# A change to a kernel

A Trainium2 kernel in raw Bass. Each change is traced through the code before it is run; then its result is given, and at the end why.

## The inputs

From the reference program:

~~~python
kernel_name = 'mk_decoder_preln_d1_seqx_r4_b667c4'
~~~

The reference program's inputs, by name, type and shape:

~~~text
x: float32 [4, 512, 256]
ctx_1024: float32 [4, 1601, 256]
L0_attn_Wz_f: float32 [256, 256]
L0_attn_bz_f: float32 [256]
L0_attn_Wh_f: float32 [256, 256]
L0_attn_bh_f: float32 [256]
L0_attn_Wz_b: float32 [256, 256]
L0_attn_bz_b: float32 [256]
L0_attn_Wh_b: float32 [256, 256]
L0_attn_bh_b: float32 [256]
L0_attn_W_out: float32 [512, 256]
L0_attn_b_out: float32 [256]
L0_xattn_Wq: float32 [256, 256]
L0_xattn_Wk: float32 [256, 256]
L0_xattn_Wv: float32 [256, 256]
L0_ffn_Wq: float32 [256, 512]
L0_ffn_bq: float32 [512]
L0_ffn_bn_gamma: float32 [64]
L0_ffn_bn_beta: float32 [64]
L0_ffn_sub_key0: float32 [32, 32]
L0_ffn_sub_key1: float32 [32, 32]
L0_ffn_expert_down: float32 [256, 256]
L0_ffn_expert_up: float32 [256, 256]
~~~

## The kernel

This version passes the check below. Parts that the changes do not touch are left out, as marked.

~~~python
import itertools
import concourse.bass as bass
from concourse import mybir
from contextlib import ExitStack
F32 = mybir.dt.float32
F32R = mybir.dt.float32r
ALU = mybir.AluOpType
ACT = mybir.ActivationFunctionType
AX = mybir.AxisListType
P = 128
BATCH, SEQ, D = 4, 512, 256
TOKENS = BATCH * SEQ
TPB = SEQ // P
TILES = TOKENS // P
DC = D // P
CTX = 1601
CT = -(-CTX // P)
CLAST = CTX - (CT - 1) * P
CPAD = CTX + CTX % 2
PIECES = DC * -(-CTX // SEQ) + (CT - 1) // 2 + 1
RAW = 4
LN_EPS = BN_EPS = 1e-5
NORM_EPS = 1e-12
HEADS, QD = 8, 64
HALF = QD // 2
KEYS, TOPK, EXPERTS = 32, 4, 256
QC = HEADS * QD // P
FIRSTS = EXPERTS // KEYS
EVICTED = 2
ATT_SCALE = float(D) ** -0.5
class Stage:
    def __init__(self, nc, ctx, name):
        self.nc, self.ctx, self.name = nc, ctx, name
    def sb(self, name, shape, dt=F32):
        return self.ctx.enter_context(self.nc.sbuf_tensor(f"{self.name}_{name}", shape, dt))
    def ps(self, name, shape, dt=F32):
        return self.ctx.enter_context(self.nc.psum_tensor(f"{self.name}_{name}", shape, dt))
    def sem(self, name):
        return self.ctx.enter_context(self.nc.semaphore(f"{self.name}_{name}"))
# ... lines 40 to 54 left out
def split_products(pe, out, pairs):
    n = len(pairs)
    for i, ((lh, ll), (rh, rl)) in enumerate(pairs):
        pe.matmul(out, lh, rh, start=(i == 0), stop=False)
        pe.matmul(out, lh, rl, start=False, stop=False)
        last = pe.matmul(out, ll, rh, start=False, stop=(i == n - 1))
    return last
def rstd_tail(dve, link, ve, root, y, t, u, rstd):
    link(dve.reciprocal(y, root))
    link(dve.tensor_tensor(t, y, y, ALU.mult))
    link(dve.scalar_tensor_tensor(out=u, in0=t, scalar=-0.5, in1=ve, op0=ALU.mult, op1=ALU.mult))
    return dve.scalar_tensor_tensor(out=rstd, in0=u, scalar=1.5, in1=y, op0=ALU.add, op1=ALU.mult)
def stage_gru(nc, keep, d):
# ... lines 68 to 70 left out
    with ExitStack() as ctx:
        st = Stage(nc, ctx, "gru")
        LEFT = keep["moments_left"]
        ZB = 3
# ... lines 75 to 98 left out
        GATES = ("Wz_f", "Wh_f", "Wz_b", "Wh_b")
        def last_bank(t):
            return pO[:, t, 0] if t < 2 else pT[:, t - 2, 0:D]
# ... lines 102 to 122 left out
        FIRST = 6
        UNITS = 2 * DC
        def pieces_at(n):
            left = BATCH * UNITS - FIRST
            return range(PIECES * (n - FIRST) // left, PIECES * (n + 1 - FIRST) // left) if n >= FIRST else range(0)
# ... lines 128 to 130 left out
                def x_tile(eng, t):
                    eng.dma_start(x_all[:, t], d["x"][0, t * P:(t + 1) * P, :]).then_inc(ld_x0[t], 16)
                def gate(eng, m):
                    eng.dma_start(w[:, m], d[GATES[m]].rearrange("(k p) n -> p k n", p=P)).then_inc(ld_w[m], 16)
# ... lines 135 to 158 left out
                def inverse_roots(ready, a, e):
                    pool.wait_ge(ve_ready, ready)
                    pool.tensor_tensor(rstd[:, a:e], ve[:, a:e], mhalf[:].broadcast_to([P, e - a]), ALU.pow)\
                        .then_inc(root_ready, 1)
# ... lines 163 to 206 left out
                def high(b):
                    act.wait_ge(xT_mm, b)
                    if b >= 2:
                        act.wait_ge(proj_mm, 2 * UNITS * (b - 1))
                    for k in range(DC):
                        last = act.activation(xTh[:, b % 2, k], pT[:, k], ACT.Copy)
                    last.then_inc(xTh_ready, 1)
# ... lines 214 to 258 left out
                def link(ins):
                    chained[0] += 1
                    ins.then_inc(dve_chain, 1)
                    dve.wait_ge(dve_chain, chained[0])
                def moments(tiles, out, stat):
                    for t in tiles:
                        last = dve.bn_stats(stat[:, t], x_all[:, t])
                    link(last)
                    for t in tiles:
                        last = dve.bn_aggr(out[:, t], stat[:, t])
                    link(last)
# ... lines 270 to 281 left out
                def low(b):
                    dve.wait_ge(xTh_ready, b)
                    if b >= 2:
                        dve.wait_ge(proj_mm, 2 * UNITS * (b - 1))
                    for k in range(DC):
                        last = dve.tensor_tensor(xTl[:, b % 2, k], pT[:, k], xTh[:, b % 2, k].bitcast(F32),
                                                 ALU.subtract)
                    last.then_inc(xTl_ready, 1)
                def weight_low(m):
                    dve.wait_ge(wh_ready, m + 1)
                    dve.tensor_tensor(wl[:, m], w[:, m], wh[:, m].bitcast(F32), ALU.subtract).then_inc(wl_dve, 1)
                def variances(b):
                    dve.wait_ge(ld_x[b], 16)
                    moments(range(b * TPB, (b + 1) * TPB), mv1, stats)
                    dve.tensor_scalar(ve[:, b * TPB:(b + 1) * TPB], mv1[:, b * TPB:(b + 1) * TPB, 1], LN_EPS, None,
                                      ALU.add).then_inc(ve_ready, 1)
# ... lines 298 to 320 left out
                def scan(b, u):
                    n = b * UNITS + u
                    dve.wait_ge(zg_ready, n + 1)
                    dve.wait_ge(gates, 3 * n + 2)
                    if b >= 2 and u == 0:
                        dve.wait_ge(out_mm, TPB * (b - 1))
                    keepg, add = c[:, n % ZB], z[:, n % ZB]
                    if u >= DC:
                        keepg, add = c[:, n % ZB, ::-1], z[:, n % ZB, ::-1]
                    dve.tensor_tensor_scan(hT[:, b % 2, u], keepg, add, 0.0, ALU.mult, ALU.add).then_inc(h_ready, 1)
# ... lines 331 to 399 left out
                def attention_weights():
                    pe.wait_ge(ld_wa, 32)
                    for ch in range(DC):
                        for k in range(DC):
                            last = pe.matmul(pO[:, 0, ch], wa[:, 0, k, ch * P:(ch + 1) * P], wa[:, 1, k],
                                             start=(k == 0), stop=(k == DC - 1))
                    last.then_inc(prep_mm, 1)
                def first_transposes():
                    for t in range(TPB):
                        pe.wait_ge(xn0_ready, t + 1)
                        for k in range(DC):
                            mm = pe.transpose(pT[:, k, t * P:(t + 1) * P], xn[:, 0, t, k * P:(k + 1) * P], ident[:])
                            if t == TPB - 1:
                                mm.then_inc(x0T_mm, 1)
# ... lines 414 to 426 left out
                def transposes(b):
                    pe.wait_ge(xn_ready, b)
                    if b == 1:
                        pe.wait_ge(x0Tl_ready, DC)
                    else:
                        pe.wait_ge(xTl_ready, b - 1)
                    for k in range(DC):
                        for t in range(TPB):
                            last = pe.transpose(pT[:, k, t * P:(t + 1) * P], xn[:, b % 2, t, k * P:(k + 1) * P],
                                                ident[:])
                    last.then_inc(xT_mm, 1)
# ... lines 438 to 450 left out
                    def add(k, t):
                        pe.wait_ge(h_ready, UNITS * b + k + 1)
                        return pe.matmul(last_bank(t), hT[:, b % 2, k, t * P:(t + 1) * P], wout[:, k],
                                         start=(k == 0), stop=(k == 2 * DC - 1))
# ... lines 455 to 507 left out
def stage_attention(nc, keep, d):
# ... lines 509 to 512 left out
    KB = -(-CPAD // SEQ)
    WIDE = -(-CPAD // (2 * KB)) * 2
    SPANS = [(a, min(a + WIDE, CPAD)) for a in range(0, CPAD, WIDE)]
    RING = 3
    GROUPS = [range(i, min(i + 4, CT)) for i in range(0, CT, 4)]
    NG = len(GROUPS)
    ORDER = "V P0 P1 E O P2 S A0 P3 A1 A2 A3"
    def at_tile(g):
# ... lines 521 to 531 left out
        if g == TILES:
            out.insert(out.index(("P", TILES - 1, 3)), ("X", BATCH, 0))
            out.insert(out.index(("A", TILES - 1, 1)), ("X", BATCH, 1))
        if g == TILES + 1:
            v, o, s = out
            out = [("F", 0, 0), v, ("F", 0, 1), ("X", BATCH + 1, 0), o, ("X", BATCH + 1, 1), s, ("F", 0, 2), ("F", 0, 3)]
        return out
    BESIDE = ("P0", "P2", "P3")
    EARLY = {"V0": 3, "P0": 3}
    def between_scores(g, j):
        return [it for it in SLOTS[g] if g < TILES and EARLY.get(f"{it[0]}{it[2]}") == j]
    LOWS = {"V0": 3, "P0": 3}
    def lows(g, j):
        return [it for it in SLOTS[g] if g < TILES and LOWS.get(f"{it[0]}{it[2]}") == j]
    def early(g):
        return [it for j in range(KB) for it in between_scores(g, j)]
    SLOTS = [at_tile(g) for g in range(TILES + 2)]
# ... lines 549 to 551 left out
    with ExitStack() as ctx:
# ... lines 553 to 587 left out
        def pieces_at(g):
            b, q = g // TPB, -(-PIECES // TPB)
            if b + 1 >= BATCH:
                n = PIECES * (BATCH - 1) + g - TPB * (BATCH - 1)
                return range(n, min(n + 1, len(pieces)))
            return range(b * PIECES + min(q * (g % TPB), PIECES), b * PIECES + min(q * (g % TPB + 1), PIECES))
        def wait_context(eng, i):
            b, n = i // PIECES + 1, i % PIECES
            if 2 <= b < BATCH:
                if n < DC * -(-CTX // SEQ):
                    eng.wait_ge(score_mm, KB * TPB * (b - 1))
                else:
                    eng.wait_ge(value_mm, NG * TPB * (b - 1))
        def half(it, which, n):
# ... lines 602 to 607 left out
            if kind == "P":
                rows = CLAST if GROUPS[i][-1] == CT - 1 else P
                m = len(GROUPS[i])
                return pT[which][0:rows, GROUPS[i][0]:GROUPS[i][0] + m], \
                    bank[0:rows, 0:m * P].rearrange("p (t n) -> p t n", n=P)
            return vT[which][:, a % 2], bank[:, 0:DC * P].rearrange("p (t n) -> p t n", n=P)
        def wait_overwrite(eng, it):
            kind, a, i = it
            if kind == "X" and a == BATCH + 1:
                eng.wait_ge(score_mm, KB * TPB * (BATCH - 1))
            elif kind == "X" and a >= 2:
                eng.wait_ge(bank_full, place[("Q", a - 1, DC - 1)] + 1)
            elif kind == "Q" and a >= 2:
                eng.wait_ge(score_mm, KB * TPB * (a - 1))
            elif kind == "P" and a >= 1:
                eng.wait_ge(value_mm, NG * (a - 1) + i + 1)
            elif kind == "V" and a >= 2:
                eng.wait_ge(bank_full, place[("O", a - 2, 0)] + 1)
        with nc.Block() as block:
# ... lines 627 to 645 left out
                def roots(n, a, e):
                    pool.wait_ge(ve_ready, n)
                    pool.tensor_tensor(rstd[:, a:e], ve[:, a:e], mhalf[:].broadcast_to([P, e - a]), ALU.pow)\
                        .then_inc(root_ready, 1)
                roots(1, TPB, 2 * TPB)
                def new_roots(b):
                    a, e = b * TPB, (b + 1) * TPB
                    pool.wait_ge(ve3_ready, b + 1)
                    pool.tensor_tensor(rstd3[:, a:e], ve3[:, a:e], mhalf[:].broadcast_to([P, TPB]), ALU.pow)\
                        .then_inc(root3_ready, 1)
# ... lines 656 to 668 left out
            def _(act):
                def high(it):
                    n = place[it]
                    act.wait_ge(bank_full, n + 1)
                    wait_overwrite(act, it)
                    to, bank = half(it, 0, n)
                    act.activation(to, bank, ACT.Copy).then_inc(bank_high, 1)
                def values(g):
                    act.wait_ge(value_mm, NG * (g + 1))
                    act.wait_ge(rinv_ready, g + 1)
                    if g >= 2:
                        act.wait_ge(bank_full, place[("V", g - 2, 0)] + 1)
                    act.activation(val[:, g % 2], pA[:, 0:D], ACT.Copy, scale=rinv[:, g % 2:g % 2 + 1])\
                        .then_inc(val_ready, 1)
                def piece_high(i):
                    act.wait_ge(ld_piece[i % RAW], 16 * (i // RAW + 1))
                    wait_context(act, i)
                    _, raw, hi, _ = pieces[i]
                    act.activation(hi, raw(i % RAW), ACT.Copy).then_inc(piece_hi, 1)
                def query(j):
                    if j == 0:
                        act.wait_ge(ld_bq, 16)
                        act.wait_ge(piece_lo, len(pieces))
                    if j < EVICTED:
                        act.wait_ge(query_mm, j + 1)
                        act.activation(keep["raw"][:, j], pS[:, j], ACT.Identity, bias=bq[:, j:j + 1]).then_inc(query_read, 1)
# ... lines 695 to 722 left out
                def note(ins):
                    ins.then_inc(dve_chain, 1)
                    chained[0] += 1
                    return chained[0]
                def link(ins):
                    dve.wait_ge(dve_chain, note(ins))
# ... lines 729 to 741 left out
                def low(it):
                    n = place[it]
                    dve.wait_ge(bank_high, halved[it] + 1)
                    wait_overwrite(dve, it)
                    to, bank = half(it, 1, n)
                    dve.tensor_tensor(to, bank, half(it, 0, n)[0].bitcast(F32), ALU.subtract).then_inc(bank_free, 1)
                def output(g):
                    n = place[("O", g, 0)]
                    dve.wait_ge(bank_full, n + 1)
                    dve.tensor_tensor(x_all[:, g], pR[:, n % RING, 0:D], x_all[:, g], ALU.add).then_inc(bank_free, 1)
                def new_moments(g):
                    dve.wait_ge(bank_free, place[("O", g, 0)] + 1)
                    link(dve.bn_stats(stats[:, g], x_all[:, g]))
                    dve.bn_aggr(mv3[:, g], stats[:, g]).then_inc(x3_ready, 1)
# ... lines 756 to 769 left out
                def left_moments():
                    left = range(keep["moments_left"] * TPB, TILES)
                    for t in left:
                        last = dve.bn_stats(stats[:, t], x_all[:, t])
                    link(last)
                    for t in left:
                        last = dve.bn_aggr(mv2[:, t], stats[:, t])
                    link(last)
                    dve.tensor_scalar(ve[:, 2 * TPB:], mv2[:, 2 * TPB:, 1], LN_EPS, None, ALU.add).then_inc(ve_ready, 1)
# ... lines 779 to 783 left out
                        dve.wait_ge(exp_ready, 2 * g)
                        if g >= 3:
                            dve.wait_ge(val_ready, g - 2)
                        link(dve.tensor_tensor(rowsum[:, h:h + 1], part[:, h, 0:1], part[:, h, 1:2], ALU.add))
                        dve.reciprocal(rinv[:, (g - 1) % 2:(g - 1) % 2 + 1], rowsum[:, (g - 1) % 2:(g - 1) % 2 + 1])\
                            .then_inc(rinv_ready, 1)
                    if g < TILES:
                        row_max(g)
                    if g == 0:
                        left_moments()
                    for it in SLOTS[g]:
                        if it[0] == "O":
                            output(it[1])
                        elif it[0] == "S":
                            new_moments(it[1])
                        elif it[0] not in "AEF" and it not in [i for j in range(KB + 1) for i in lows(g, j)]:
                            low(it)
                    if g >= 1 and g % TPB == 0 and g // TPB + 1 < BATCH:
                        normalise(g // TPB + 1)
                    if TPB < g < TILES and g % TPB == 1:
                        a = g - 1 - TPB
                        dve.wait_ge(x3_ready, a + TPB)
                        dve.tensor_scalar(ve3[:, a:a + TPB], mv3[:, a:a + TPB, 1], LN_EPS, None, ALU.add)\
                            .then_inc(ve3_ready, 1)
                    if g >= TILES - 1 and g <= TILES:
                        normalise(BATCH + g - TILES + 1)
            @block.tensor
            def _(pe):
                def scores(g):
                    b, t = g // TPB, g % TPB
                    if b >= 1:
                        pe.wait_ge(bank_free, place[("Q", b, DC - 1)] + 1)
                    if b >= 1 and t == 0:
                        pe.wait_ge(piece_lo, PIECES * b)
                        pe.wait_ge(pad_set, 2)
                    for j in range(KB):
                        for it in between_scores(g, j):
                            item(it)
                        if g >= 1 and j == 0:
                            pe.wait_ge(exp_ready, 2 * g - 1)
                        if g >= 1 and j == KB - 1:
                            pe.wait_ge(exp_ready, 2 * g)
                        a, e = SPANS[j]
                        split_products(pe, pS[:, j, 0:e - a], [
                            (tuple(q[:, k, t * P:(t + 1) * P] for q in qT[b % 2]),
                             (cTh[b % 2][:, k, a:e], cTl[b % 2][:, k, a:e])) for k in range(DC)]).then_inc(score_mm, 1)
                def item(it):
                    kind, a, i = it
                    if kind == "A":
                        pe.wait_ge(bank_free, place[("P", a, i)] + 1)
                        if i == 0 and a >= 1:
                            pe.wait_ge(val_ready, a)
                        for kt in GROUPS[i]:
                            rows, par = (CLAST if kt == CT - 1 else P), (a // TPB) % 2
                            l = [p[0:rows, kt] for p in pT]
                            r = [c[par][0:rows, kt] for c in (cNh, cNl)]
                            pe.matmul(pA[:, 0:D], l[0], r[0], start=(kt == 0), stop=False)
                            pe.matmul(pA[:, 0:D], l[0], r[1], start=False, stop=False)
                            last = pe.matmul(pA[:, 0:D], l[1], r[0], start=False, stop=(kt == CT - 1))
                        last.then_inc(value_mm, 1)
                        return
                    if kind == "F":
                        if i == 0:
                            pe.wait_ge(bank_free, place[("X", BATCH, DC - 1)] + 1)
                            pe.wait_ge(piece_lo, len(pieces))
                            pe.wait_ge(exp_ready, 2 * TILES)
                        cols = slice(i * P, (i + 1) * P)
                        split_products(pe, pS[:, i], [
                            ((keep["wqh"][:, k, cols], keep["wql"][:, k, cols]), (xT[0][:, k], xT[1][:, k]))
                            for k in range(DC)]).then_inc(query_mm, 1)
                        return
                    n = place[it]
                    if n >= RING:
                        pe.wait_ge(bank_free, n - RING + 1)
                    bank = pR[:, n % RING]
                    if kind == "X":
                        pe.wait_ge(xn_ready, a)
                        for t in range(TPB):
                            last = pe.transpose(bank[:, t * P:(t + 1) * P], xn[:, t, i * P:(i + 1) * P], ident[:])
                    elif kind == "Q":
                        pe.wait_ge(bank_free, place[("X", a, DC - 1)] + 1)
                        last = split_products(pe, bank, [
                            ((Mh[:, k, i * P:(i + 1) * P], Ml[:, k, i * P:(i + 1) * P]), (xT[0][:, k], xT[1][:, k]))
                            for k in range(DC)])
                    elif kind == "P":
                        pe.wait_ge(exp_ready, 2 * a + 1 if (GROUPS[i][-1] + 1) * P <= (KB - 1) * WIDE else 2 * a + 2)
                        for m, kt in enumerate(GROUPS[i]):
                            rows = CLAST if kt == CT - 1 else P
                            last = pe.transpose(bank[0:rows, m * P:(m + 1) * P], prob[:, a % 2, kt * P:kt * P + rows],
                                                ident[:])
                    elif kind == "V":
                        pe.wait_ge(val_ready, a + 1)
                        for k in range(DC):
                            last = pe.transpose(bank[:, k * P:(k + 1) * P], val[:, a % 2, k * P:(k + 1) * P], ident[:])
                    else:
                        pe.wait_ge(bank_free, place[("V", a, 0)] + 1)
                        last = split_products(pe, bank[:, 0:D], [
                            ((vT[0][:, a % 2, k], vT[1][:, a % 2, k]), (WvTh[:, k], WvTl[:, k])) for k in range(DC)])
                    last.then_inc(bank_full, 1)
                for g in range(TILES + 2):
                    if g < TILES:
                        scores(g)
                    for it in SLOTS[g]:
                        if it[0] not in "ES" and it not in early(g):
                            item(it)
def stage_ffn(nc, keep, d):
    x_all, ident, mv3, rstd3, mhalf = (keep[n] for n in ("x", "ident", "mv3", "rstd3", "mhalf"))
    raw, pQ, key, bq = (keep[n] for n in ("raw", "pQ", "key", "bq"))
    wqh, wql = keep["wqh"], keep["wql"]
    PER = 2
    GROUPS = TILES // PER
    HALVES = 2 * HEADS
    PAIR = 2 * KEYS
    LIFT = 16.0
    LIST = 3 * TOPK
    REST = KEYS - FIRSTS
    NEAR = FIRSTS + KEYS
    COLS = PER * P
    WEIGH, SUM = 4, 3
    PB = 3
    BATCHES = [range(0, 1), range(1, 2), range(2, 4), range(4, 6), range(6, GROUPS)]
    MOST = max(len(b) for b in BATCHES) * PER * HALVES
    QS = BATCH * QC
    ES = BATCH * DC
    with ExitStack() as ctx:
        st = Stage(nc, ctx, "ffn")
        down = keep["down"]
        dnh, dnl = (st.sb(n, [P, DC, D], F32R) for n in ("dnh", "dnl"))
        up = st.sb("up", [P, DC, D])
        affine = st.sb("affine", [P, 2])
        keysq, keyn, keyT = st.sb("keysq", [P, P]), st.sb("keyn", [P, P]), st.sb("keyT", [P, P])
        k2, ku, kinv = (st.sb(n, [P, 1]) for n in ("k2", "ku", "kinv"))
        pair = st.sb("pair", [P, P])
        group_of = st.sb("group_of", [P, 4])
        ve3 = st.sb("ve3", [P, TPB])
        xn = st.sb("xn", [P, 2, TPB, D])
        q0 = xn[:, 0].rearrange("p t d -> p (t d)").rearrange("p (c n) -> p c n", n=COLS)
        qT = st.sb("qT", [P, QC, TOKENS - SEQ])
        gT = st.sb("gT", [P, DC, TOKENS])
        xTs = [keep["xT0"], keep["qT0"]] + [[st.sb(f"xT{b}{n}", [P, DC, SEQ], F32R) for n in "hl"] for b in range(2, BATCH)]
        stats = st.sb("stats", [P, QS, 6])
        mv, avg = st.sb("mv", [P, 2]), st.sb("avg", [P, 2])
        nmean, diff, bve, brstd = (st.sb(n, [P, 1]) for n in ("nmean", "diff", "bve", "brstd"))
        bn = st.sb("bn", [P, 2])
        sq = st.sb("sq", [P, 2, QC, COLS])
        primed = st.sb("primed", [P, 1])
        n2, nroot, nt, nu = (st.sb(n, [P, MOST]) for n in ("n2", "nroot", "nt", "nu"))
        ninv = st.sb("ninv", [P, TILES, HALVES])
        s = st.sb("s", [P, 2, HEADS, PAIR])
        e = st.sb("e", [P, 2, PER, HEADS, PAIR])
        top = st.sb("top", [P, 2, PER, HEADS, LIST])
        picked = st.sb("picked", [P, 2, HEADS, NEAR])
        near = st.sb("near", [P, 2, PER, HEADS, NEAR])
        share = st.sb("share", [P, PER * HEADS, FIRSTS])
        own = st.sb("own", [P, PER])
        first = st.sb("first", [P, 2, PER, HEADS, FIRSTS])
        clamped = st.sb("clamped", [P, 2, PER])
        prod = st.sb("prod", [P, PB, HEADS, EXPERTS])
        hT = st.sb("hT", [P, 2, DC, P])
        pT = pW = st.ps("pT", [P, DC, SEQ])
        pO, pS = pQ[:, 0:2], pQ[:, 2:4]
        pK = pN = st.ps("pK", [P, SEQ])
        pB = st.ps("pB", [P, SEQ])
        ny = pB[:, 128:128 + MOST]
        total = pB[:, 256:256 + PER * HALVES].rearrange("p (h s) -> p h s", s=2)
        inv = pB[:, 320:320 + PER * HALVES].rearrange("p (h s) -> p h s", s=2)
        lead = pB[:, 384:384 + PER * HEADS * FIRSTS].rearrange("p (t h i) -> p t h i", t=PER, i=FIRSTS)
        def query(c, a, e):
            return raw[:, c, a:e] if a < SEQ else qT[:, c, a - SEQ:e - SEQ]
        def expert_bank(m):
            return (pB[:], pK[:], pB[:], pK[:], pT[:, 0], pT[:, 1], pO[:, 0], pO[:, 1])[m]
        ld_small, ld_up = st.sem("ld_small"), st.sem("ld_up")
        pair_ready, const_ready, dve_chain = (st.sem(n) for n in ("pair_ready", "const_ready", "dve_chain"))
        ve3_ready, rstd3_ready, k2_ready, kinv_ready, bve_ready, brstd_ready = (
            st.sem(n) for n in ("ve3_ready", "rstd3_ready", "k2_ready", "kinv_ready", "bve_ready", "brstd_ready"))
        down_high, down_low = st.sem("down_high"), st.sem("down_low")
        keyn_ready, key_mm, key_ready = st.sem("keyn_ready"), st.sem("key_mm"), st.sem("key_ready")
        xn_ready, xT_mm, xTh_ready, xTl_ready = (st.sem(n) for n in ("xn_ready", "xT_mm", "xTh_ready", "xTl_ready"))
        query_mm, query_read, expert_mm, gelu_ready = (
            st.sem(n) for n in ("query_mm", "query_read", "expert_mm", "gelu_ready"))
        mv_ready, avg_mm, bn_ready = st.sem("mv_ready"), st.sem("avg_mm"), st.sem("bn_ready")
        sq_ready, sq_pool, norm_mm, n2_ready, nroot_ready, ninv_ready = (
            st.sem(n) for n in ("sq_ready", "sq_pool", "norm_mm", "n2_ready", "nroot_ready", "ninv_ready"))
        q_ready_dve, q_ready_pool, q_ready_act = (st.sem(n) for n in ("q_ready_dve", "q_ready_pool", "q_ready_act"))
        score_mm, s_ready, raised, top_ready, e_ready, picked_ready, near_ready = (
            st.sem(n) for n in ("score_mm", "s_ready", "raised", "top_ready", "e_ready", "picked_ready", "near_ready"))
        weights_ready, prod_ready, prod_done, part_pool, part_dve, weight_mm, h_ready, out_mm = (
            st.sem(n) for n in ("weights_ready", "prod_ready", "prod_done", "part_pool", "part_dve", "weight_mm",
                                "h_ready", "out_mm"))
        y_ready, y_added, stored = st.sem("y_ready"), st.sem("y_added"), st.sem("stored")
        def wait_output(eng, i):
            if i < ADDED:
                eng.wait_ge(y_ready, i + 1)
            else:
                eng.wait_ge(y_added, i - ADDED + 1)
        FIRST_POOL, FIRST_ACT = 2, 4
        LASTS = TILES - PER
        SHARE = {LASTS - 1: HEADS // 2, LASTS: HEADS - 5, LASTS + 1: HEADS - 5}
        LATE_GELU = 6
        ADDED = TILES - WEIGH
        RAISED_APART = 12
        def wait_squares(eng, n, chunks):
            if n == 1:
                eng.wait_ge(sq_pool, chunks)
            else:
                eng.wait_ge(sq_ready, QC * max(n - 1, 0) + chunks)
        def wait_query(eng, n, chunks):
            if n < FIRST_POOL:
                eng.wait_ge(q_ready_dve, QC * n + chunks)
            elif n < FIRST_ACT:
                eng.wait_ge(q_ready_pool, QC * (n - FIRST_POOL) + chunks)
            else:
                eng.wait_ge(q_ready_act, QC * (n - FIRST_ACT) + chunks)
        def weights_at(i):
            return i // PER + 1 if i < LASTS else LASTS // PER + 1 + i - LASTS
        def outer(eng, i, a, b, factor=None):
            n, t = i // PER, i % PER
            shape = [P, b - a, FIRSTS, KEYS]
            second = near[:, n % 2, t, a:b, FIRSTS:NEAR]
            return eng.tensor_tensor(prod[:, i % PB, a:b].rearrange("p h (i j) -> p h i j", j=KEYS),
                                     (factor if factor is not None else first[:, n % 2, t])[:, a:b]
                                     .unsqueeze(3).broadcast_to(shape),
                                     second.unsqueeze(2).broadcast_to(shape), ALU.mult)
        with nc.Block() as block:
            @block.sync
            def _(sp):
                sp.dma_start(affine[:], d["bn"]).then_inc(ld_small, 16)
                sp.dma_start(up[:], d["up"].rearrange("(c p) n -> p c n", p=P)).then_inc(ld_up, 16)
                o = d["out"].rearrange("b (t p) d -> (b t) p d", p=P)
                for i in range(TILES):
                    wait_output(sp, i)
                    sp.dma_start(o[i], x_all[:, i]).then_inc(stored, 16)
                sp.wait_ge(stored, 16 * TILES)
            @block.gpsimd
            def _(pool):
                pool.wait_ge(ve3_ready, 1)
                pool.tensor_tensor(rstd3[:, TILES - TPB:], ve3[:], mhalf[:].broadcast_to([P, TPB]), ALU.pow)\
                    .then_inc(rstd3_ready, 1)
                pool.wait_ge(k2_ready, 1)
                pool.tensor_tensor(kinv[:], k2[:], mhalf[:], ALU.pow).then_inc(kinv_ready, 1)
                pool.memset(pair[:], 0.0).then_inc(pair_ready, 1)
                pool.memset(group_of[:], 0.0).then_inc(const_ready, 1)
                for n, off in enumerate((0, QD, -QD)):
                    pool.wait_ge(pair_ready, n + 1)
                    pool.affine_select(out=pair[:], in_=pair[:], compare_op=ALU.not_equal, fill=0.5, base=off,
                                       pattern=[[-1, P]], channel_multiplier=1).then_inc(pair_ready, 1)
                pool.wait_ge(const_ready, 1)
                pool.wait_ge(pair_ready, 4)
                for q in range(4):
                    pool.memset(group_of[q * HALF:(q + 1) * HALF, q:q + 1], 1.0).then_inc(const_ready, 1)
                pool.wait_ge(const_ready, 5)
                pool.wait_ge(bve_ready, 1)
                pool.tensor_tensor(brstd[:], bve[:], mhalf[:], ALU.pow).then_inc(brstd_ready, 1)
                pool.wait_ge(bn_ready, 1)
                for c in range(QC):
                    pool.wait_ge(q_ready_dve, QC + QC)
                    q = query(c, COLS, 2 * COLS)
                    pool.tensor_tensor(sq[:, 1, c], q, q, ALU.mult).then_inc(sq_pool, 1)
                for n in range(FIRST_POOL, FIRST_ACT):
                    for c in range(QC):
                        q = query(c, n * COLS, (n + 1) * COLS)
                        pool.tensor_scalar(q, q, bn[:, 0:1], bn[:, 1:2], ALU.mult, ALU.add).then_inc(q_ready_pool, 1)
                def selected(i):
                    pool.wait_ge(picked_ready, i + 1)
                    pool.tensor_tensor(near[:, (i // PER) % 2, i % PER], e[:, (i // PER) % 2, i % PER, :, REST:PAIR],
                                       picked[:, i % 2], ALU.subtract).then_inc(near_ready, 1)
                def products(i, half):
                    n, t = i // PER, i % PER
                    if half == 0:
                        pool.wait_ge(weights_ready, weights_at(i))
                        if i >= PB:
                            pool.wait_ge(weight_mm, i - PB + 1)
                        outer(pool, i, 0, HEADS // 2).then_inc(prod_ready, 1)
                        pool.wait_ge(prod_ready, i + 1)
                        last = prod[:, i % PB, 0, EXPERTS - 1:EXPERTS]
                        pool.tensor_tensor(last, last, clamped[:, n % 2, t:t + 1], ALU.add).then_inc(prod_done, 1)
                    else:
                        outer(pool, i, HEADS // 2, HEADS).then_inc(prod_done, 1)
                def part(i):
                    pool.wait_ge(weights_ready, weights_at(i))
                    pool.wait_ge(weight_mm, i - PB + 1)
                    outer(pool, i, 0, SHARE[i]).then_inc(part_pool, 1)
                for i in range(PER):
                    selected(i)
                for i in range(0, LASTS, PER):
                    products(i, 0)
                    products(i, 1)
                    selected(i + PER)
                    products(i + 1, 0)
                    selected(i + PER + 1)
                    if i + 1 not in SHARE:
                        products(i + 1, 1)
                for i in range(LASTS, TILES):
                    part(i)
            @block.scalar
            def _(act):
                def high(b):
                    act.wait_ge(xT_mm, b - 1)
                    for k in range(DC):
                        last = act.activation(xTs[b][0][:, k], pT[:, k], ACT.Copy)
                    last.then_inc(xTh_ready, 1)
                def evict(n):
                    b, j = n // QC, n % QC
                    if n >= QC:
                        act.wait_ge(query_mm, n - QC + 1)
                    act.activation(query(j, b * SEQ, (b + 1) * SEQ), pQ[:, n % 4], ACT.Identity,
                                   bias=bq[:, j:j + 1]).then_inc(query_read, 1)
                def gelu(m):
                    b, c = m // DC, m % DC
                    act.wait_ge(expert_mm, m + 1)
                    act.activation(gT[:, c, b * SEQ:(b + 1) * SEQ], expert_bank(m), ACT.Gelu).then_inc(gelu_ready, 1)
                for n in range(EVICTED, QC):
                    evict(n)
                act.activation(dnh[:], down[:], ACT.Copy).then_inc(down_high, 1)
                for b in range(1, BATCH):
                    for j in range(QC):
                        evict(b * QC + j)
                        if j == 1 and b + 1 < BATCH:
                            high(b + 1)
                    for c in range(DC):
                        gelu((b - 1) * DC + c)
                def normed(n):
                    for c in range(QC):
                        q = query(c, n * COLS, (n + 1) * COLS)
                        act.activation(q, q, ACT.Identity, scale=bn[:, 0:1], bias=bn[:, 1:2])\
                            .then_inc(q_ready_act, 1)
                def squared(n):
                    if n >= 2:
                        act.wait_ge(norm_mm, n - 1)
                    else:
                        act.wait_ge(bn_ready, 1)
                    for c in range(QC):
                        q = query(c, n * COLS, (n + 1) * COLS)
                        if n >= 1:
                            wait_query(act, n, c + 1)
                            act.activation(sq[:, n % 2, c], q, ACT.Square).then_inc(sq_ready, 1)
                        else:
                            act.activation(sq[:, 0, c], q, ACT.Square, scale=bn[:, 0:1], bias=bn[:, 1:2])\
                                .then_inc(sq_ready, 1)
                def norm_roots(k):
                    act.wait_ge(n2_ready, k + 1)
                    m = len(BATCHES[k]) * PER * HALVES
                    act.activation(nroot[:, 0:m], n2[:, 0:m], ACT.Sqrt).then_inc(nroot_ready, 1)
                def exponentials(i):
                    n, t = i // PER, i % PER
                    if n >= 2:
                        act.wait_ge(near_ready, i - 2 * PER + 1)
                    if i >= RAISED_APART:
                        act.wait_ge(score_mm, i + 1)
                        act.wait_ge(ninv_ready, len(BATCHES))
                        for part, done in ((1, e_ready), (0, raised)):
                            for h in range(HEADS):
                                g = 2 * h + part
                                last = act.activation(e[:, n % 2, t, h, part * KEYS:(part + 1) * KEYS],
                                                      pS[:, i % 2, g * KEYS:(g + 1) * KEYS], ACT.Exp,
                                                      scale=ninv[:, i, g:g + 1])
                            last.then_inc(done, 1)
                        act.wait_ge(raised, i + 1)
                        act.activation(e[:, n % 2, t, :, 0:KEYS], e[:, n % 2, t, :, 0:KEYS], ACT.Copy, scale=LIFT)\
                            .then_inc(e_ready, 1)
                        return
                    act.wait_ge(s_ready, i + 1)
                    act.activation(e[:, n % 2, t, :, 0:KEYS], s[:, i % 2, :, 0:KEYS], ACT.Exp).then_inc(raised, 1)
                    act.activation(e[:, n % 2, t, :, KEYS:PAIR], s[:, i % 2, :, KEYS:PAIR], ACT.Exp).then_inc(e_ready, 1)
                    act.wait_ge(raised, i + 1)
                    act.activation(e[:, n % 2, t, :, 0:KEYS], e[:, n % 2, t, :, 0:KEYS], ACT.Copy, scale=LIFT)\
                        .then_inc(e_ready, 1)
                def read_output(i):
                    act.wait_ge(out_mm, i + 1)
                    act.activation(x_all[:, i], pO[:, i % 2, 0:D], ACT.Copy).then_inc(y_ready, 1)
                act.activation(primed[:], ident[:, 0:1], ACT.Sqrt)
                squared(0)
                norm_roots(0)
                exponentials(0)
                exponentials(1)
                norm_roots(1)
                squared(2)
                for i in range(TILES):
                    n, t = i // PER, i % PER
                    if 2 <= i + 1 < TILES:
                        exponentials(i + 1)
                    if t == 0:
                        for k in range(2, len(BATCHES)):
                            if n + 2 == BATCHES[k][-1]:
                                norm_roots(k)
                    if i == 4:
                        for m in range(LATE_GELU, ES):
                            gelu(m)
                    if t == 1 and n + 3 < GROUPS:
                        if n + 3 >= FIRST_ACT:
                            normed(n + 3)
                        squared(n + 3)
                    if i - WEIGH - 1 >= 0:
                        read_output(i - WEIGH - 1)
                read_output(ADDED - 1)
            @block.vector
            def _(dve):
                chained = [0]
                def note(ins):
                    ins.then_inc(dve_chain, 1)
                    chained[0] += 1
                    return chained[0]
                def need(count):
                    dve.wait_ge(dve_chain, count)
                def link(ins):
                    need(note(ins))
                def normalise(b):
                    for t in range(TPB):
                        i = b * TPB + t
                        last = dve.tensor_scalar(xn[:, b % 2, t], x_all[:, i], mv3[:, i, 0:1], rstd3[:, i:i + 1],
                                                 ALU.subtract, ALU.mult)
                    last.then_inc(xn_ready, 1)
                def low(b):
                    dve.wait_ge(xTh_ready, b - 1)
                    for k in range(DC):
                        last = dve.tensor_tensor(xTs[b][1][:, k], pT[:, k], xTs[b][0][:, k].bitcast(F32), ALU.subtract)
                    last.then_inc(xTl_ready, 1)
                def moments(n):
                    if n >= EVICTED:
                        dve.wait_ge(query_read, n - EVICTED + 1)
                    return dve.bn_stats(stats[:, n], query(n % QC, n // QC * SEQ, (n // QC + 1) * SEQ))
                dve.tensor_scalar(ve3[:], mv3[:, TILES - TPB:, 1], LN_EPS, None, ALU.add).then_inc(ve3_ready, 1)
                normalise(2)
                link(dve.tensor_tensor(keysq[:], key[:], key[:], ALU.mult))
                link(dve.tensor_reduce(ku[:], keysq[:], AX.X, ALU.add))
                dve.tensor_scalar(k2[:], ku[:], NORM_EPS ** 2, None, ALU.max).then_inc(k2_ready, 1)
                for n in range(QC):
                    moments(n)
                dve.wait_ge(kinv_ready, 1)
                dve.tensor_scalar(keyn[:], key[:], kinv[:], None, ALU.mult).then_inc(keyn_ready, 1)
                for b in range(1, BATCH):
                    for j in range(QC):
                        last = moments(b * QC + j)
                        if j == 1 and b + 1 < BATCH:
                            low(b + 1)
                            if b == 1:
                                dve.wait_ge(down_high, 1)
                                dve.tensor_tensor(dnl[:], down[:], dnh[:].bitcast(F32), ALU.subtract).then_inc(down_low, 1)
                                dve.wait_ge(rstd3_ready, 1)
                                normalise(3)
                    if b == 1:
                        dve.wait_ge(key_mm, 1)
                        dve.tensor_copy(keyT[:], pK[:, 0:P]).then_inc(key_ready, 1)
                link(last)
                dve.bn_aggr(mv[:], stats[:]).then_inc(mv_ready, 1)
                dve.wait_ge(avg_mm, 1)
                dve.tensor_scalar(avg[:, 1:2], pB[:, 1:2], BN_EPS, None, ALU.add)
                dve.tensor_scalar(nmean[:], pB[:, 0:1], -1.0, None, ALU.mult)
                link(dve.tensor_tensor(diff[:], mv[:, 0:1], pB[:, 0:1], ALU.subtract))
                dve.tensor_scalar(bve[:], diff[:], diff[:], avg[:, 1:2], ALU.mult, ALU.add).then_inc(bve_ready, 1)
                dve.wait_ge(ld_small, 16)
                dve.wait_ge(brstd_ready, 1)
                link(dve.tensor_tensor(bn[:, 0:1], affine[:, 0:1], brstd[:], ALU.mult))
                dve.tensor_scalar(bn[:, 1:2], bn[:, 0:1], nmean[:], affine[:, 1:2], ALU.mult, ALU.add).then_inc(bn_ready, 1)
                dve.wait_ge(bn_ready, 1)
                def normed():
                    for c in range(QC):
                        dve.tensor_scalar(q0[:, c], query(c, 0, COLS), bn[:, 0:1], bn[:, 1:2], ALU.mult, ALU.add)\
                            .then_inc(q_ready_dve, 1)
                    for c in range(QC):
                        q = query(c, COLS, 2 * COLS)
                        dve.tensor_scalar(q, q, bn[:, 0:1], bn[:, 1:2], ALU.mult, ALU.add).then_inc(q_ready_dve, 1)
                def squares(k):
                    m = len(BATCHES[k]) * PER * HALVES
                    a = BATCHES[k][0] * PER * HALVES
                    dve.wait_ge(norm_mm, BATCHES[k][-1] + 1)
                    dve.tensor_scalar(n2[:, 0:m], pN[:, a:a + m], NORM_EPS ** 2, None, ALU.max).then_inc(n2_ready, 1)
                def inverse_norm_steps(k):
                    m = len(BATCHES[k]) * PER * HALVES
                    yy, t, u = ny[:, 0:m], nt[:, 0:m], nu[:, 0:m]
                    dve.wait_ge(nroot_ready, k + 1)
                    a = note(dve.reciprocal(yy, nroot[:, 0:m]))
                    yield
                    need(a)
                    a = note(dve.scalar_tensor_tensor(out=t, in0=n2[:, 0:m], scalar=-0.5, in1=yy, op0=ALU.mult,
                                                      op1=ALU.mult))
                    yield
                    need(a)
                    a = note(dve.tensor_tensor(u, t, yy, ALU.mult))
                    yield
                    need(a)
                    to = ninv[:, BATCHES[k][0] * PER:(BATCHES[k][-1] + 1) * PER].rearrange("p t g -> p (t g)")
                    dve.scalar_tensor_tensor(out=to, in0=u, scalar=1.5, in1=yy, op0=ALU.add,
                                             op1=ALU.mult).then_inc(ninv_ready, 1)
                    yield
                def scaled(i):
                    k = [i // PER in b for b in BATCHES].index(True)
                    dve.wait_ge(score_mm, i + 1)
                    dve.wait_ge(ninv_ready, k + 1)
                    if i >= 2:
                        dve.wait_ge(e_ready, 2 * (i - 1))
                    by = ninv[:, i].unsqueeze(2).broadcast_to([P, HALVES, KEYS])
                    dve.tensor_tensor(s[:, i % 2].rearrange("p h (s k) -> p (h s) k", k=KEYS),
                                      pS[:, i % 2].rearrange("p (g k) -> p g k", k=KEYS), by, ALU.mult).then_inc(s_ready, 1)
                def largest(i, half, steps):
                    n, t = i // PER, i % PER
                    a = (1 - half) * TOPK
                    for h in range(HEADS):
                        ins = dve.max(top[:, n % 2, t, h, a:a + 2 * TOPK],
                                      e[:, n % 2, t, h, half * KEYS:(half + 1) * KEYS])
                        if h % 2 == 1:
                            next(steps, None)
                    ins.then_inc(top_ready, 1)
                def remove(i):
                    n, t = i // PER, i % PER
                    dve.wait_ge(top_ready, 2 * i + 2)
                    if i >= 2:
                        dve.wait_ge(near_ready, i - 1)
                    for h in range(HEADS):
                        ins = dve.match_replace(picked[:, i % 2, h], top[:, n % 2, t, h, 0:2 * TOPK],
                                                e[:, n % 2, t, h, REST:PAIR], 0.0)
                    ins.then_inc(picked_ready, 1)
                def weight_steps(n, a=0, e=PER):
                    h = n % 2
                    part = [P, (e - a) * HEADS, FIRSTS]
                    lists = top[:, h, a:e].rearrange("p t h k -> p (t h) k")[:, :, 0:2 * TOPK].rearrange(
                        "p h (s k) -> p h s k", s=2)
                    kept = near[:, h, a:e].rearrange("p t h k -> p (t h) k")
                    rows = slice(a * HEADS, e * HEADS)
                    c = note(dve.tensor_reduce(total[:, rows], lists, AX.X, ALU.add))
                    yield
                    need(c)
                    c = note(dve.reciprocal(inv[:, rows], total[:, rows]))
                    yield
                    need(c)
                    dve.wait_ge(near_ready, n * PER + e)
                    c = note(dve.tensor_tensor(share[:, rows], kept[:, :, 0:FIRSTS], inv[:, rows, 1:2].broadcast_to(part),
                                               ALU.mult))
                    yield
                    need(c)
                    c = note(dve.tensor_tensor(first[:, h, a:e].rearrange("p t h i -> p (t h) i"), share[:, rows],
                                               inv[:, rows, 0:1].broadcast_to(part), ALU.mult))
                    if n * PER + e > LASTS - 1:
                        need(c)
                        dve.tensor_copy(lead[:, a:e], first[:, h, a:e])
                    c = note(dve.tensor_reduce(own[:, a:e], share[:, rows].rearrange("p (t h) i -> p t (h i)", t=e - a),
                                               AX.X, ALU.add))
                    yield
                    need(c)
                    dve.tensor_scalar(clamped[:, h, a:e], own[:, a:e], -1.0, float(HEADS), ALU.mult, ALU.add)\
                        .then_inc(weights_ready, 1)
                    yield
                def shared_products(i):
                    n, t = i // PER, i % PER
                    dve.wait_ge(weights_ready, weights_at(i))
                    dve.wait_ge(weight_mm, i - PB + 1)
                    if i >= LASTS:
                        c = note(outer(dve, i, HEADS - 1, HEADS, lead[:, t]))
                        outer(dve, i, SHARE[i], HEADS - 1, lead[:, t])
                        last = prod[:, i % PB, HEADS - 1, EXPERTS - 1:EXPERTS]
                        need(c)
                        dve.tensor_tensor(last, last, clamped[:, n % 2, t:t + 1], ALU.add).then_inc(part_dve, 1)
                    else:
                        outer(dve, i, SHARE[i], HEADS, lead[:, t]).then_inc(part_dve, 1)
                def weigh(i):
                    dve.wait_ge(weight_mm, i + 1)
                    if i >= 2:
                        dve.wait_ge(out_mm, i - 1)
                    dve.tensor_tensor(hT[:, i % 2], pW[:, i % 2, 0:DC * P].rearrange("p (c n) -> p c n", n=P),
                                      gT[:, :, i * P:(i + 1) * P], ALU.mult).then_inc(h_ready, 1)
# ... lines 1344 to 1349 left out
                for i in range(TILES):
                    n, t = i // PER, i % PER
                    if t == 0:
                        norm_batch = [k for k in range(2, len(BATCHES)) if n + 2 == BATCHES[k][-1]]
                        steps = itertools.chain(weight_steps(n - 1) if n >= 1 else iter(()),
                                                *(inverse_norm_steps(k) for k in norm_batch if i > 2))
                    if i == TILES - 1:
                        steps = itertools.islice(final := weight_steps(n, 0, 1), 2)
                    if 3 <= i + 1 < RAISED_APART:
                        scaled(i + 1)
                    dve.wait_ge(e_ready, 2 * i + 1)
# ... lines 1361 to 1395 left out
            def _(pe):
                def transposes(b):
                    pe.wait_ge(xn_ready, b - 1)
                    if b >= 3:
                        pe.wait_ge(xTl_ready, b - 2)
                    for k in range(DC):
                        for t in range(TPB):
                            last = pe.transpose(pT[:, k, t * P:(t + 1) * P], xn[:, b % 2, t, k * P:(k + 1) * P],
                                                ident[:])
                    last.then_inc(xT_mm, 1)
# ... lines 1406 to 1418 left out
                def norms(n):
                    k = [n in b for b in BATCHES].index(True)
                    if k >= 1 and n == BATCHES[k][0]:
                        pe.wait_ge(n2_ready, k)
                    for c in range(QC):
                        wait_squares(pe, n, c + 1)
                        for t in range(PER):
                            a = (n * PER + t) * HALVES + 4 * c
                            last = pe.matmul(pN[:, a:a + 4], sq[:, n % 2, c, t * P:(t + 1) * P], group_of[:], start=True, stop=True)
                    last.then_inc(norm_mm, 1)
                def scores(i):
                    wait_query(pe, i // PER, QC)
                    if i - 2 >= RAISED_APART:
                        pe.wait_ge(raised, i - 1)
                    elif i >= 2:
                        pe.wait_ge(s_ready, i - 1)
                    for c in range(QC):
                        q = q0[:, c, i * P:(i + 1) * P] if i < PER else query(c, i * P, (i + 1) * P)
                        last = pe.matmul(pS[:, i % 2, c * P:(c + 1) * P], q, keyT[:], start=True, stop=True)
                    last.then_inc(score_mm, 1)
                def sum_heads(i):
# ... lines 1440 to 1447 left out
                    for c in range(DC):
                        for h in range(HEADS):
                            last = pe.matmul(pW[:, i % 2, c * P:(c + 1) * P], prod[:, i % PB, h, c * P:(c + 1) * P],
                                             ident[:], start=(h == 0), stop=(h == HEADS - 1), is_transpose=True)
                    last.then_inc(weight_mm, 1)
                def dense(count):
                    pe.wait_ge(gelu_ready, LATE_GELU)
                    for m in range(count):
                        pe.matmul(pT[:, 1], wqh[:, m % DC, 0:P], xTs[BATCH - 1][0][:, m % DC], start=True, stop=True)
                def mix(i):
                    if i >= 2:
                        wait_output(pe, i - 2)
                    if i < ADDED:
                        pe.matmul(pO[:, i % 2, 0:D], ident[:], x_all[:, i], start=True, stop=False)
                    pe.wait_ge(h_ready, i + 1)
                    for c in range(DC):
                        last = pe.matmul(pO[:, i % 2, 0:D], hT[:, i % 2, c], up[:, c], start=(c == 0 and i >= ADDED),
                                         stop=(c == DC - 1))
                    last.then_inc(out_mm, 1)
# ... lines 1467 to 1489 left out
                pe.wait_ge(gelu_ready, 3)
                pe.matmul(pB[:, 0:2], pair[:], mv[:], start=True, stop=True).then_inc(avg_mm, 1)
                expert_product(LATE_GELU - 1)
                expert_product(LATE_GELU)
# ... lines 1494 to 1542 left out
        def halves(at, i):
            for n in ("cTh", "cTl"):
                keep.setdefault(n, []).append(at.sb(f"{n}{i}", [P, DC, CPAD], F32R))
            for n in ("cNh", "cNl"):
                keep.setdefault(n, []).append(at.sb(f"{n}{i}", [P, CT, D], F32R))
# ... lines 1548 to 1557 left out
    def by_feature(v):
        return v.reshape(-1, P).T
# ... lines 1560 to 1570 left out
def kernel(**inputs):
    import numpy as np
    import concourse.bacc as bacc
    from concourse.bass_utils import run_bass_kernel_spmd
    nc = bacc.Bacc("TRN2", target_bir_lowering=False, num_devices=1)
    arrays = layout(np, {n: np.asarray(v) for n, v in inputs.items()})
    d = {n: nc.dram_tensor(f"in_{n}", v.shape, mybir.dt.from_np(v.dtype), kind="ExternalInput").ap()
         for n, v in arrays.items()}
    d["out"] = nc.dram_tensor("out", (BATCH, SEQ, D), F32, kind="ExternalOutput").ap()
    program(nc, d)
    r = run_bass_kernel_spmd(nc, [{f"in_{n}": v for n, v in arrays.items()}], core_ids=[0])
    return r.results[0]["out"]
~~~

## The check

Each version is built for the chip and then run in the instruction-level simulator with its race detector on. The run must end, and the outputs must be finite and agree with the reference within bounds. A version can fail by a data race, a semaphore race, a deadlock, NaN or inf, wrong values, a read of memory that it has not written, or a refusal by the build. The simulator fills memory that was never written with NaN and refuses most reads of bytes that still belong to an earlier tile. The race detector takes semaphore waits and drains, with what follows from them, as order. Queue order serves between TensorE's matmuls and transposes, except in the row-tile case below; on another engine it does not order a compute instruction's write after an earlier compute instruction's read, whatever the distance. It also counts as data races, when nothing orders them, two engines on one PSUM bank and 32-partition quadrant, reads included; two matmuls from different row tiles of one tiling mode into one bank and quadrant; and two Pool instructions in which different Q7 cores both read or both write the same 16 partitions, the cores being counted from each operand's start partition. A wait on an engine's compute instruction covers its earlier compute instructions. Most reads of SBUF or PSUM bytes last written under another tensor's name are refused, padding included.

## Change 1, to the kernel above

~~~diff
--- before.py
+++ after.py
@@ -981,7 +981,7 @@
         SHARE = {LASTS - 1: HEADS // 2, LASTS: HEADS - 5, LASTS + 1: HEADS - 5}
         LATE_GELU = 6
         ADDED = TILES - WEIGH
-        RAISED_APART = 12
+        RAISED_APART = 11
         def wait_squares(eng, n, chunks):
             if n == 1:
                 eng.wait_ge(sq_pool, chunks)
@@ -1130,7 +1130,7 @@
                         act.wait_ge(near_ready, i - 2 * PER + 1)
                     if i >= RAISED_APART:
                         act.wait_ge(score_mm, i + 1)
-                        act.wait_ge(ninv_ready, len(BATCHES))
+                        act.wait_ge(ninv_ready, [n in b for b in BATCHES].index(True) + 1)
                         for part, done in ((1, e_ready), (0, raised)):
                             for h in range(HEADS):
                                 g = 2 * h + part
~~~

### Trace

1. The hunks.
 - `RAISED_APART` goes from 12 to 11. This reaches the ACT branch in `exponentials`, the PE branch in `scores`, and the DVE guard `3 <= i + 1 < RAISED_APART`. Tile 11 is affected: `pS[:, 1]` (`pQ` bank 3), `e[:, 1, 1]`, `s[:, 1]`, `ninv[:, 11]`, and semaphores `s_ready`, `raised`, `e_ready`.
 - The ACT wait on `ninv_ready` changes from `len(BATCHES)` = 5 to the index of the tile's batch plus 1.

2. Counts of the new wait. BATCHES are [0], [1], [2,3], [4,5], [6,7]. For i=11, n=5, index 3, so the wait is 4. For i=12 and 15, n=6 and 7, index 4, so the wait is 5, as before. Column 11 of `ninv` is written by `inverse_norm_steps(3)`, whose `to` spans tiles 8 to 11 and whose last instruction increments `ninv_ready` for batch 3. Batches finish in order on DVE with one increment each, so value 4 covers the column. The k=4 steps write columns 12 to 15, disjoint from the read.

3. Can value 4 be reached before ACT needs it? ACT issues `norm_roots(3)` at i=6 (n+2=5), and `exponentials(11)` at i=10. DVE's `scaled(8)` at i=7 waits for the same value 4, so its producer stands earlier in the DVE stream. Had the wait stayed 5, ACT would stall before its own `norm_roots(4)`, issued later at i=10; the second hunk removes that cycle.

4. `s_ready` counts. `scaled` now ends at tile 10, total 11. ACT `exponentials(10)` waits `s_ready` 11, met. PE `scores(12)`: i-2=10 is below 11, waits `s_ready` 11, met by `scaled(10)`. PE `scores(13)`: i-2=11 takes `raised >= 12`. No printed wait asks for 12 of `s_ready`.

5. `raised` counts. Both branches add exactly one per tile, so `exponentials(11)` makes it 12. In the apart branch the part order is `((1, e_ready), (0, raised))`, so `raised` follows the last of sixteen reads of `pS[:, 1]`, and the wait covers ACT's earlier ones. `scores(13)` therefore overwrites a bank nobody reads. The RAW side is `act.wait_ge(score_mm, i + 1)` = 12.

6. Does any other engine touch that bank during the ACT reads? `scaled(9)` was its last DVE reader, and `scores(11)` waited `s_ready` 10. `scores(12)` and `scaled(10)` use bank 0 of `pS`. `dense` writes `pT[:, 1]`. No conflict is found.

7. `e[:, 1, 1]` is rewritten after tile 7. `near_ready >= 11-4+1 = 8` comes from `selected(7)`, which waits `picked_ready` 8 from `remove(7)`, which waits `top_ready` 16. All readers are before the write. `e_ready` reaches 23 after the part-1 exponentials and 24 after the LIFT copy; DVE's `2*i+1` = 23 wants part 1. The copy waits `raised` 12, its own producer. Only ACT increments these two, so no wait is met by a foreign increment.

8. Does the dropped DVE synchronisation expose anything? ACT loses `s_ready` 12. Its following `norm_roots(4)` overwrites `nroot`, read by DVE for batch 3; `ninv_ready` 4 and `n2_ready` 5 cover that. DVE loses waits on `score_mm` 12 and `e_ready` 20, but it then waits `e_ready` 21 in the same iteration. `largest(11)` rewriting `top[:, 1, 1]` is ordered after `remove(7)` through near_ready and e_ready; weight-step reads use linked notes. `s[:, 1]` has no later writer.

9. New dependence: `scores(13)` now waits for ACT at i=10, behind i=9's `normed(7)`, `squared(7)` (`norm_mm` 6) and `read_output(4)` (`out_mm` 5). Would PE issue `mix(4)` or `norms(5)` after `scores(13)`? The PE loop is left out. The printed waits already make `scores(14)` depend on `raised` 13, hence on ACT's `read_output(5)` and `mix(5)`; the new dependence is the same pattern one tile earlier. The new ACT chain itself needs `score_mm` 12, `near_ready` 8 and `ninv_ready` 4, none needing `scores(13)`. No cycle can be shown; the exact PE position stays unseen.

10. Operands: ACT reads fp32 PSUM with a `[P, 1]` SBUF scale `ninv[:, 11, g:g+1]` and writes SBUF. The Trainium skill's ScalarE page allows pointer scales and PSUM reads. The computed value is exp(score·ninv), which equals the scaled route up to rounding. No allocation changes.

11. Weighing: no fault follows from the printed lines. The riskiest new access is ACT reading `ninv[:, 11]` and `pS[:, 1]`, closed by the `ninv_ready` 4 and `score_mm` 12 waits, with the overwrite closed by `raised` 12. The remaining doubt is the unseen PE order, a possible hang. The forecast is a pass.

Verdict before the run: it passes the check (chance of passing: 88 in 100).

### Result

The version passed the check. It also gave the right result on a Trainium2 chip.

## Why change 1 passed

A near version deadlocked:

~~~text
DeadlockException: Deadlock detected!
simulate(): machine quiescent with 54 timeline(s) still parked — deadlock:
  core 0 I-4406: parked on SemWait { wait: SyncWait { sync_type: semaphore, id: 239, ant_name: Some("ffn_y_ready"), wait_mode: sem_ge_imm, wait_value: Some(6), wait_reg: None }, receive_overhead_ns: 0 }
  core 0 I-4546: parked on SemWait { wait: SyncWait { sync_type: semaphore, id: 229, ant_name: Some("ffn_picked_ready"), wait_mode: sem_ge_imm, wait_value: Some(11), wait_reg: None }, receive_overhead_ns: 35 }
[cut]
~~~

From that version to this one:

~~~diff
--- before.py
+++ after.py
@@ -1131,5 +1131,5 @@
                     if i >= RAISED_APART:
                         act.wait_ge(score_mm, i + 1)
-                        act.wait_ge(ninv_ready, len(BATCHES))
+                        act.wait_ge(ninv_ready, [n in b for b in BATCHES].index(True) + 1)
                         for part, done in ((1, e_ready), (0, raised)):
                             for h in range(HEADS):
~~~

The easiest place to break is the `ninv_ready` wait in ACT's apart branch. With `RAISED_APART = 11`, tile 11 takes that branch, and ACT issues `exponentials(i + 1)` for it at i = 10. In that same iteration `norm_roots(4)` stands after it, since n = 5 and `n + 2 == BATCHES[k][-1]` is 7.

The near version waited for `len(BATCHES)`, which is 5. The fifth increment comes from `inverse_norm_steps(4)` on DVE, which first needs `nroot_ready` 5. Only `norm_roots(4)` gives that, and it sits behind the blocked ACT wait, so the cycle closes.

The message fits. SP is parked on `ffn_y_ready` 6, which needs `read_output(5)` from ACT's same iteration. Pool is parked on `ffn_picked_ready` 11, which needs `remove(10)`; likely DVE is stuck before it on `nroot_ready`, inside the steps that `largest` draws. The printed part names neither the ACT nor the DVE wait.

The indexed wait asks for 4 at tile 11. `inverse_norm_steps(3)` supplies it after `norm_roots(3)` at i = 6, and its output covers tiles 8 to 11. The kernel before the change kept 5 safely because tile 12 was its first apart tile, issued at i = 11 after `norm_roots(4)`. The rule comes from the code: ACT cannot wait for a result whose input it issues later.

The trace in hindsight. The forecast was right. Step 3 decided it by stating the cycle that a wait of 5 would form and that the second hunk removes; step 2 showed that 4 covers column 11. Recounted: `ninv_ready` 4, `raised` 12 for `scores(13)`, `near_ready` 8, and `e_ready` 23 then 24 all hold. Step 9 rested on the left-out PE loop; the result settles its doubt about a hang in the simulator, and the chip run gave the right result.

To carry over. When a changed threshold makes an in-order engine take a wait one tile earlier, check that the awaited count does not depend on an instruction that the same engine issues later. Then check that a lowered count still covers the element read.
